# A change to a kernel

A Trainium2 kernel in Tile for eight cores. Each change is traced through the code before it is run; then its result is given, and at the end why.

## The inputs

From the reference program:

~~~python
kernel_name = 'mk_conv_seq_d2_conv_nhwc256_95fdbd'
~~~

The reference program's inputs, by name, type and shape, before any split over the cores:

~~~text
x: bfloat16 [4, 64, 256, 256]
L0_conv_z: bfloat16 [1, 256, 33]
L0_conv_Xw1: bfloat16 [33, 64]
L0_conv_Xb1: bfloat16 [64]
L0_conv_Xw2: bfloat16 [64, 64]
L0_conv_Xb2: bfloat16 [64]
L0_conv_Xw3: bfloat16 [64, 64]
L0_conv_Xb3: bfloat16 [64]
L0_conv_Xwo: bfloat16 [64, 64]
L0_conv_Xfreq: bfloat16 [1, 64]
L0_conv_Yw1: bfloat16 [33, 64]
L0_conv_Yb1: bfloat16 [64]
L0_conv_Yw2: bfloat16 [64, 64]
L0_conv_Yb2: bfloat16 [64]
L0_conv_Yw3: bfloat16 [64, 64]
L0_conv_Yb3: bfloat16 [64]
L0_conv_Ywo: bfloat16 [64, 64]
L0_conv_Yfreq: bfloat16 [1, 64]
L0_conv_bias: bfloat16 [64]
~~~

## The kernel

This version passes the check below.

~~~python
import math
import numpy as np
import ml_dtypes
import concourse.bass as bass
from concourse import mybir
from concourse.libnrt import PhysicalAddress, get_dma_mask_from_physical, logical_to_physical_core_id
BF = mybir.dt.bfloat16
F32 = mybir.dt.float32
ALU = mybir.AluOpType
ACT = mybir.ActivationFunctionType
POOL = mybir.EngineType.Pool
B, C, H, W = 4, 64, 256, 256
NCH = 8
NSAMP = -(-B * H * W // 9)
OFF = [4 * b % 9 for b in range(B)]
PW = 1160
IX = 136
MAGIC = 12582912.0
ROWS = 4096
def input_shard_spec():
    ax = ("core_a", "core_b", "hbm")
    return {
        "x": (None, ax, None, None),
        "L0_conv_Xwo": (None, ax),
        "L0_conv_Ywo": (None, ax),
        "L0_conv_bias": (ax,),
    }
def _decay_table():
    t = np.linspace(0.0, 1.0, 256).astype(np.float32)
    deltas = np.linspace(math.log(0.01) / 1.5, math.log(0.01) / 0.3, 64).astype(np.float32)
    d = np.exp(-t[None, :] * np.abs(deltas)[:, None]).astype(np.float32)
    tab = np.zeros((8, 16, 256), np.float32)
    for r in range(8):
        tab[r, 0:8] = d[8 * r:8 * r + 8] / 512.0
        tab[r, 8:16] = d[8 * r:8 * r + 8]
    return tab.reshape(128, 256)
def rev(ap, start, n):
    return bass.AP(ap.tensor, ap.offset + start, [list(ap.ap[0]), [-1, n]])
def kernel(tc, ins, outs):
    nc = tc.nc
    out = outs[0]
    x = ins["x"]
    L = lambda n: ins["L0_conv_" + n]
    dec_d = nc.inline_tensor(_decay_table(), name="decay_tab")
    idb_d = nc.inline_tensor(np.eye(128, dtype=np.float32).astype(ml_dtypes.bfloat16), name="ident_b")
    idf_np = np.zeros((64, 3, 64), np.float32)
    idf_np[:, 0] = np.eye(64)
    idf_np[:, 1] = 1.5 * np.eye(64)
    idf_np[:, 2] = 0.01 * np.eye(64)
    idf_d = nc.inline_tensor(idf_np.reshape(64, 192), name="ident_f")
    yd = [nc.dram_tensor(f"yd{b}", [NCH, H * W], BF) for b in range(B)]
    pid = nc.sync.partition_id()
    keep = tc.sbuf_pool(name="keep", bufs=1)
    keepp = keep.__enter__()
    X = [keepp.tile([128, ROWS], BF, name=f"X{b}") for b in range(B)]
    O = X
    BD = keepp.tile([128, 128], BF, name="BD")
    nb = keepp.tile([128, 1], F32, name="nb")
    psA = tc.psum_pool(name="psA", bufs=2)
    psa = psA.__enter__()
    convc = tc.sbuf_pool(name="conv", bufs=1)
    cp = convc.__enter__()
    xs = [cp.tile([128, NCH, 2, 256], BF, name=f"xs{b}") for b in range(B)]
    A = [cp.tile([128, 2, PW], BF, name=f"A{c}") for c in range(NCH)]
    TX = [cp.tile([128, 256], BF, name=f"TX{c}") for c in range(NCH)]
    TY = [cp.tile([128, 392], BF, name=f"TY{c}") for c in range(NCH)]
    XS = cp.tile([128, 9, NCH, 29], BF, name="XS")
    Cs = cp.tile([128, 8, NCH, 36], BF, name="Cs")
    Z = cp.tile([128, 9, NCH, 36], BF, name="Z")
    idx = cp.tile([128, 432], BF, name="idx")
    idb = idx[:, IX:IX + 128]
    DB = cp.tile([128, NCH, 128], BF, name="DB")
    idf = cp.tile([64, 3, 64], F32, name="idf")
    z_sb = cp.tile([128, 2, 33], BF, name="z_sb")
    zT = cp.tile([33, 256], BF, name="zT")
    W1 = cp.tile([33, 128], BF, name="W1")
    W23b = cp.tile([128, 2, 64], BF, name="W23b")
    WOb = cp.tile([128, 8], BF, name="WOb")
    W2 = cp.tile([128, 128], F32, name="W2")
    W3 = cp.tile([128, 128], F32, name="W3")
    WO = cp.tile([128, 16], F32, name="WO")
    brow = cp.tile([1, 3, 128], BF, name="brow")
    ones1 = cp.tile([1, 128], BF, name="ones1")
    fqb = cp.tile([128, 1], BF, name="fqb")
    fq = cp.tile([128, 1], F32, name="fq")
    biasb = cp.tile([1, 8], BF, name="biasb")
    biasc = cp.tile([128, 8], F32, name="biasc")
    dec = cp.tile([16, 256], F32, name="dec")
    hrev = cp.tile([16, 512], BF, name="hrev")
    G = cp.tile([64, 65], F32, name="G")
    Gall = cp.tile([64, 8, 65], F32, name="Gall")
    ones64 = cp.tile([64, 128], F32, name="ones64")
    sy, sc, gp = nc.sync, nc.scalar, nc.gpsimd
    zd = L("z") if len(L("z").shape) == 2 else L("z")[0]
    sy.dma_start(out=z_sb[:], in_=zd.rearrange("(a p) e -> p a e", p=128))
    sc.dma_start(out=idb, in_=idb_d[:, :])
    sy.dma_start(out=W1[:, 0:64], in_=L("Xw1")[:, :])
    sc.dma_start(out=W1[:, 64:128], in_=L("Yw1")[:, :])
    for l in range(3):
        for k, n in enumerate("XY"):
            gp.dma_start(out=brow[0:1, l, 64 * k:64 * k + 64], in_=L(f"{n}b{l + 1}")[None, :])
    sy.dma_start(out=fqb[0:64, :], in_=L("Xfreq").rearrange("a f -> f a"))
    sc.dma_start(out=fqb[64:128, :], in_=L("Yfreq").rearrange("a f -> f a"))
    def load_x(b, h):
        sy.dma_start(out=xs[b][:, 4 * h:4 * h + 4], in_=x[b, 4 * h:4 * h + 4].rearrange("c (k p) w -> p (c k) w", p=128))
    sc.dma_start(out=W23b[0:64, 0, :], in_=L("Xw2")[:, :])
    sc.dma_start(out=W23b[64:128, 0, :], in_=L("Yw2")[:, :])
    load_x(0, 0)
    sc.dma_start(out=W23b[0:64, 1, :], in_=L("Xw3")[:, :])
    sc.dma_start(out=W23b[64:128, 1, :], in_=L("Yw3")[:, :])
    load_x(1, 0)
    sc.dma_start(out=WOb[0:64, :], in_=L("Xwo")[:, :])
    sc.dma_start(out=WOb[64:128, :], in_=L("Ywo")[:, :])
    gp.dma_start(out=biasb[:], in_=L("bias")[None, :])
    sy.dma_start(out=dec[:], in_=dec_d[bass.ds(pid * 16, 16), :])
    load_x(2, 0)
    load_x(3, 0)
    nc.vector.memset(ones1[:], 1.0)
    nc.vector.memset(W2[:], 0.0)
    nc.vector.memset(W3[:], 0.0)
    nc.vector.memset(WO[:], 0.0)
    gp.memset(hrev[:, 256:512], 0.0)
    gp.memset(idx[:, 0:IX], 0.0)
    gp.memset(idx[:, IX + 128:432], 0.0)
    gp.memset(Z[:, 8, :, :], 1.0)
    gp.memset(Cs[:, 7, :, :], 0.0)
    for c in range(NCH):
        gp.memset(TY[c][:, 0:8], 0.0)
        gp.memset(TY[c][:, 264:392], 0.0)
        for k in range(2):
            a = A[c][:, k, :]
            gp.memset(bass.AP(a.tensor, a.offset + 256, [list(a.ap[0]), [288, 4], [1, 40]]), 0.0)
    gp.memset(ones64[:], 1.0)
    with tc.sbuf_pool(name="mlp", bufs=2) as mp:
        pz = psa.tile([33, 256], BF, name="pz", tag="m")
        for a in range(2):
            nc.tensor.transpose(pz[:, 128 * a:128 * a + 128], z_sb[:, a, :], idb)
        nc.vector.tensor_copy(zT[:], pz[:])
        nc.vector.tensor_scalar(fq[:], fqb[:], 1.0 / (2.0 * math.pi), None, ALU.mult)
        def widen(l):
            for k in range(2):
                p = slice(64 * k, 64 * k + 64)
                if l < 2:
                    nc.vector.tensor_copy((W2, W3)[l][p, p], W23b[p, l, :])
                else:
                    nc.vector.tensor_copy(WO[p, 8 * k:8 * k + 8], WOb[p, :])
        hprev = [zT[:, 0:128], zT[:, 128:256]]
        for l, Wl in enumerate((W1, W2, W3)):
            pms = []
            for f in range(2):
                pm = psa.tile([128, 128], F32, name="pm", tag="m")
                nc.tensor.matmul(pm[:], brow[0:1, l, :], ones1[:], start=True, stop=False)
                nc.tensor.matmul(pm[:], Wl[:], hprev[f], start=False, stop=True)
                pms.append(pm)
            hn = []
            for f in range(2):
                pm = pms[f]
                t = mp.tile([128, 128], F32, name="t", tag=f"t{f}")
                u = mp.tile([128, 128], F32, name="u", tag=f"u{f}")
                nf = mp.tile([128, 128], F32, name="nf", tag=f"nf{f}")
                h = mp.tile([128, 128], F32, name="h", tag=f"h{f}")
                nc.vector.tensor_scalar(t[:], pm[:], fq[:], MAGIC, ALU.mult, ALU.add)
                nc.scalar.activation(u[:], pm[:], ACT.Identity, scale=fq[:])
                nc.vector.scalar_tensor_tensor(nf[:], t[:], MAGIC, u[:], ALU.subtract, ALU.subtract)
                nc.scalar.activation(h[:], nf[:], ACT.Sin, scale=-6.283185)
                hn.append(h[:])
            hprev = hn
            widen(l)
        po = psa.tile([16, 256], F32, name="po", tag="m")
        for f in range(2):
            nc.tensor.matmul(po[:, 128 * f:128 * f + 128], WO[:], hprev[f], start=True, stop=True)
        nc.vector.tensor_tensor(rev(hrev[:, :], 255, 256), po[:], dec[:], ALU.mult)
    def strip_src(row):
        s = hrev[row:row + 1, :]
        return bass.AP(s.tensor, s.offset, [list(s.ap[0]), [1, 128], [1, 256]])
    def strip_x(c):
        sy.dma_start(out=TX[c][:], in_=strip_src(c))
    def strip_y(c):
        sy.dma_start(out=TY[c][:, 8:264], in_=strip_src(8 + c))
    strip_x(0)
    strip_x(1)
    strip_y(0)
    for c in range(2, NCH):
        strip_x(c)
        strip_y(c - 1)
        if c < 6:
            load_x(c - 2, 1)
    strip_y(NCH - 1)
    sy.dma_start(out=idf[:], in_=idf_d[:, :].rearrange("p (a s) -> p a s", a=3))
    pb = psa.tile([128, 8], F32, name="pb", tag="m")
    nc.tensor.matmul(pb[:], ones1[:], biasb[:], start=True, stop=True)
    nc.vector.tensor_copy(biasc[:], pb[:])
    for c in range(1, NCH, 2):
        gp.tensor_scalar(DB[:, c, :], idb, biasc[:, c:c + 1], None, ALU.mult)
    def sampled_x(h):
        for t in range(3):
            px = psa.tile([128, 3, 4, 29], F32, name="px", tag="c")
            for u in range(3):
                s = 3 * t + u
                for hc in range(2):
                    for b in range(B):
                        j = IX + (2 * s) % 9 - OFF[b] - 128 * hc
                        xv = xs[b][:, 4 * h, hc, :]
                        src = bass.AP(xv.tensor, xv.offset + s, [list(xv.ap[0]), [512, 4], [9, 29 if s < 4 else 28]])
                        o = px[32 * b:32 * b + 32, u, :, 0:29 if s < 4 else 28]
                        nc.tensor.matmul(o, idx[:, j:j + 280:9], src, start=(hc == 0), stop=(hc == 1))
            bb = biasc[:, 4 * h:4 * h + 4]
            for s0, s1, n in ((3 * t, min(3 * t + 3, 4), 29), (max(3 * t, 4), 3 * t + 3, 28)):
                if s1 <= s0:
                    continue
                bv = bass.AP(bb.tensor, bb.offset, [list(bb.ap[0]), [0, s1 - s0], [1, 4], [0, n]])
                nc.vector.tensor_tensor(XS[:, s0:s1, 4 * h:4 * h + 4, 0:n], px[:, s0 - 3 * t:s1 - 3 * t, :, 0:n], bv, ALU.mult)
    gp.memset(XS[:, 4:9, :, 28], 0.0)
    def stage1(c, b):
        p1 = psa.tile([128, 2, 256], F32, name="p1", tag=("s1", "s2")[b % 2])
        for wc in range(2):
            nc.tensor.matmul(p1[:, wc, :], xs[b][:, c, 0, 128 * wc:128 * wc + 128], rev(TX[c][:, :], 255, 256), start=True, stop=False)
            nc.tensor.matmul(p1[:, wc, 128:256], xs[b][:, c, 1, 128 * wc:128 * wc + 128], rev(TX[c][:, :], 255, 128), start=False, stop=True)
        o = 288 * b + OFF[b]
        if b == 3:
            nc.vector.tensor_copy(A[c][:, :, o:o + 256], p1[:])
        else:
            nc.scalar.copy(A[c][:, :, o:o + 256], p1[:])
    def sampled(c):
        pc = psa.tile([128, 9, 29], F32, name="pc", tag="c")
        ty = TY[c][:, :]
        for s in range(9):
            r = (2 * s) % 9
            for wc in range(2):
                i0 = 14 * wc
                src = bass.AP(ty.tensor, ty.offset + 8 + 255 + 128 * wc - s - 9 * i0, [list(ty.ap[0]), [-9, 29 - i0]])
                nc.tensor.matmul(pc[:, s, i0:29], A[c][:, wc, r:r + 9 * 127 + 1:9], src, start=(wc == 0), stop=(wc == 1))
        dst = Cs[:, 0:7, c, :].rearrange("p d (s i) -> p d s i", i=4)
        a = pc[:, :, 0:28].rearrange("p s (d i) -> p d s i", i=4)
        v = XS[:, :, c, 0:28].rearrange("p s (d i) -> p d s i", i=4)
        nc.vector.tensor_tensor(dst, a, v, ALU.add)
        nc.vector.tensor_tensor(Cs[:, 7, c, 0:33:4], pc[:, :, 28], XS[:, :, c, 28], ALU.add)
    sampled_x(0)
    for c in range(NCH):
        for b in range(B):
            stage1(c, b)
        if c == 3:
            sampled_x(1)
        if c > 0:
            sampled(c - 1)
    sampled(NCH - 1)
    def bulk1(b, c):
        p2 = psa.tile([128, 2, 256], F32, name="p2", tag=("s1", "s2")[c % 2])
        o = 288 * b + OFF[b]
        for e in range(2):
            nc.tensor.matmul(p2[:, e, :], A[c][:, 0, o + 128 * e:o + 128 * e + 128], rev(TY[c][:, :], 8 + 255, 256), start=True, stop=False)
            if c % 2:
                nc.tensor.matmul(p2[:, e, :], DB[:, c, :], xs[b][:, c, e], start=False, stop=False)
            nc.tensor.matmul(p2[:, e, 128:256], A[c][:, 1, o + 128 * e:o + 128 * e + 128], rev(TY[c][:, :], 8 + 255, 128), start=False, stop=True)
        y = yp.tile([128, 2, 256], BF, name="y", tag="y")
        if c % 2:
            nc.scalar.copy(y[:], p2[:])
        else:
            nc.vector.scalar_tensor_tensor(y[:], xs[b][:, c], biasc[:, c:c + 1], p2[:], ALU.mult, ALU.add)
        sy.dma_start(out=yd[b][c].rearrange("(e p w) -> p e w", e=2, w=256), in_=y[:])
    def bulk(b, c0=0, c1=NCH):
        for c in range(c0, c1):
            bulk1(b, c)
    yp_c = tc.sbuf_pool(name="yp", bufs=8)
    yp = yp_c.__enter__()
    np_c = tc.sbuf_pool(name="nsp", bufs=2)
    npl = np_c.__enter__()
    with tc.collective(replica_groups=[list(range(8))], shared_outs=[Z[:], Gall[:]] + [t[:] for t in X], sems=6) as cc:
        inc = cc.remote_dma_broadcast_einops(Z[:, 0:8], Cs[:], remote_sem=cc.sems[0], rearrange="R p S c j -> S p R c j")
        cc.wait_inc(cc.sems[0], inc, acquire=[Z[:]])
        def send_bulk(b):
            i = cc.remote_dma_broadcast_einops(X[b][:], yd[b][:, :], remote_sem=cc.sems[2 + b], rearrange="R c (S q f) -> S (q R c) f", sizes={"q": 2, "f": ROWS})
            cc.wait_inc(cc.sems[2 + b], i, acquire=[X[b][:]])
        bulk(0)
        pg = psa.tile([64, 72], F32, name="pg", tag="c")
        for j in range(36):
            nc.tensor.matmul(pg[:], Z[:, 0:8, :, j].rearrange("p r c -> p (r c)"), Z[:, 0:9, :, j].rearrange("p r c -> p (r c)"), start=(j == 0), stop=(j == 35))
        nc.scalar.copy(G[:], pg[:, 0:65])
        inc = cc.remote_dma_broadcast_einops(Gall[:], G[:], remote_sem=cc.sems[1], repeat="R p f -> S p R f")
        cc.wait_inc(cc.sems[1], inc, acquire=[Gall[:]])
        send_bulk(0)
        bulk(1)
        send_bulk(1)
        bulk(2)
        send_bulk(2)
        with tc.high_priority():
            gs = npl.tile([64, 65], F32, name="gs", tag="gs")
            nc.vector.tensor_reduce(gs[:], Gall[:].rearrange("p r f -> p f r"), mybir.AxisListType.X, ALU.add)
            cov = npl.tile([64, 64], F32, name="cov", tag="cov")
            nc.vector.scalar_tensor_tensor(cov[:], gs[:, 0:64], 1.0 / NSAMP, idf[:, 2, :], ALU.mult, ALU.add)
            mean = npl.tile([64, 1], F32, name="mean", tag="mean")
            nc.vector.tensor_scalar(mean[:], gs[:, 64:65], 1.0 / NSAMP, None, ALU.mult)
            sq = npl.tile([64, 64], F32, name="sq", tag="sq")
            rss = npl.tile([64, 1], F32, name="rss", tag="rss")
            nc.vector.scalar_tensor_tensor(sq[:], cov[:], 1.0, cov[:], ALU.mult, ALU.mult, accum_out=rss[:])
            pn = psa.tile([128, 1], F32, name="pn", tag="m")
            nc.tensor.matmul(pn[:], ones64[:], rss[:], start=True, stop=True)
            nrm = npl.tile([128, 2], F32, name="nrm", tag="nrm")
            inv = npl.tile([128, 2], F32, name="inv", tag="inv")
            nc.scalar.activation(nrm[:, 0:1], pn[:], ACT.Sqrt)
            nc.vector.reciprocal(inv[:, 0:1], nrm[:, 0:1])
            nc.scalar.activation(nrm[:, 1:2], nrm[:, 0:1], ACT.Sqrt)
            nc.vector.reciprocal(inv[:, 1:2], nrm[:, 1:2])
            Wt = npl.tile([64, 128], F32, name="Wt", tag="Wt")
            nc.vector.tensor_scalar(Wt[:, 0:64], cov[:], inv[0:64, 0:1], -0.5, ALU.mult, ALU.mult)
            Wn = npl.tile([64, 128], F32, name="Wn", tag="Wt")
            nc.vector.tensor_tensor(Wn[:, 64:128], Wt[:, 0:64], idf[:, 1, :], ALU.add)
            pw = psa.tile([64, 64], F32, name="pw0", tag="m")
            nc.tensor.matmul(pw[:], Wn[:, 64:128], Wt[:, 0:64], start=True, stop=True)
            nc.scalar.copy(Wn[:, 0:64], pw[:])
            Wt = Wn
            for it in range(1, 5):
                pT = psa.tile([64, 64], F32, name="pT", tag="m")
                nc.tensor.matmul(pT[:], idf[:, 1, :], idf[:, 0, :], start=True, stop=False)
                nc.tensor.matmul(pT[:], Wt[:, 64:128], Wt[:, 0:64], start=False, stop=True)
                T = npl.tile([64, 2, 64], F32, name="T", tag="T")
                if it < 4:
                    nc.scalar.copy(T[:, 0, :], pT[:])
                    pw = psa.tile([64, 128], F32, name="pw", tag="m")
                    nc.tensor.matmul(pw[:], T[:, 0, :], Wt[:], start=True, stop=True)
                    Wt = npl.tile([64, 128], F32, name="Wt2", tag="Wt")
                    nc.scalar.copy(Wt[:], pw[:])
                else:
                    nc.scalar.copy(T[:, 0, :], pT[:])
                    nc.vector.tensor_copy(T[:, 1, :], pT[:])
                    pw = psa.tile([128, 64], F32, name="pD", tag="m")
                    nc.tensor.matmul(pw[:], T[:].rearrange("p a f -> p (a f)"), Wt[:, 64:128], start=True, stop=True)
            Df = npl.tile([64, 2, 64], F32, name="Df", tag="Df")
            nc.vector.memset(BD[:], 0.0)
            nc.vector.tensor_scalar(BD[0:64, 0:64], pw[0:64, :], inv[0:64, 1:2], None, ALU.mult)
            nc.scalar.mul(BD[64:128, 64:128], pw[64:128, :], inv[64:128, 1:2])
            for a in range(2):
                nc.vector.tensor_scalar(Df[:, a, :], pw[0:64, :], inv[0:64, 1:2], None, ALU.mult)
            pnb = psa.tile([128, 1], F32, name="pnb", tag="m")
            nc.tensor.matmul(pnb[:], Df[:].rearrange("p a f -> p (a f)"), mean[:], start=True, stop=True)
            nc.scalar.mul(nb[:], pnb[:], -1.0)
        bulk(3)
        send_bulk(3)
    np_c.__exit__(None, None, None)
    yp_c.__exit__(None, None, None)
    convc.__exit__(None, None, None)
    def apply(b):
        for k in range(8):
            pa = psa.tile([128, 512], F32, name="pa", tag=("s1", "s2")[k % 2])
            nc.tensor.matmul(pa[:], BD[:], X[b][:, 512 * k:512 * k + 512], start=True, stop=True)
            o = O[b][:, 512 * k:512 * k + 512]
            if k % 2 == 0:
                nc.scalar.activation(o, pa[:], ACT.Identity, bias=nb[:])
            else:
                nc.vector.tensor_scalar(o, pa[:], nb[:], None, ALU.add)
    ov = out.rearrange("b c h w -> b c (h w)")
    def store(r, b, tile):
        for q in range(2):
            o = (32 * r + 16 * q) * W
            sy.dma_start(out=ov[b, :, o:o + ROWS], in_=tile[64 * q:64 * q + 64, :])
    for b in range(B):
        apply(b)
        with tc.If(pid == 0):
            store(0, b, O[b])
    with tc.sbuf_pool(name="slots", bufs=1) as slp:
        slot = [[slp.tile([128, ROWS], BF, name=f"sl{k}_{b}") for b in range(B)] for k in range(5)]
        slot += [[nc.dram_tensor(f"sd{k}_{b}", [128, ROWS], BF) for b in range(B)] for k in range(2)]
        def gather(pairs):
            outs_ = [slot[k][b][:] for _, k in pairs for b in range(B)]
            with tc.collective(replica_groups=[list(range(8))], shared_outs=outs_, sems=len(outs_)) as g:
                for arm in tc.SwitchCoreId([POOL], n=256):
                    base = arm.logical - arm.logical % 8
                    rank = arm.logical % 8
                    phys = [logical_to_physical_core_id(base + r, arm.node_id_4, trn_type="TRN2") for r in range(8)]
                    dpa = PhysicalAddress.from_phys(phys[0])
                    mask = [get_dma_mask_from_physical(phys[r], phys[0]) for r in range(8)]
                    mine = [k for r, k in pairs if r == rank]
                    for n_, (r, k) in enumerate(pairs):
                        if r != rank:
                            continue
                        for b in range(B):
                            g.remote_dma(slot[k][b][:], O[b][:], remote_sem=g.sems[n_ * B + b], pid=dpa.pnc, routing_id=dpa.rid, dma_engine_mask=mask[r])
                    if not mine:
                        g.wait_entry_barrier(synchronizes=[nb[:]])
                    if rank == 0:
                        for n_, (r, k) in enumerate(pairs):
                            for b in range(B):
                                g.wait_inc(g.sems[n_ * B + b], bin(mask[r]).count("1"), acquire=[slot[k][b][:]])
            with tc.If(pid == 0):
                for b in range(B):
                    for r, k in pairs:
                        store(r, b, slot[k][b])
        gather([(1, 0), (2, 1), (3, 2), (4, 3), (5, 4), (6, 5), (7, 6)])
    psA.__exit__(None, None, None)
    keep.__exit__(None, None, None)
~~~

## The check

Each version is built for the chip and then run in the instruction-level simulator with its race detector on. The run must end, and the outputs must be finite and agree with the reference within bounds. A version can fail by a data race, a semaphore race, a deadlock, NaN or inf, wrong values, a read of memory that it has not written, or a refusal by the build. The simulator fills memory that was never written with NaN and refuses most reads of bytes that still belong to an earlier tile. Tile gives a tile its slot at its first write; tiles of one tag take their slots in the order in which the code first writes them, while other ready work may be reordered; a deadlock over slots is found when the kernel is built.

## Change 1, to the kernel above

~~~diff
--- before.py
+++ after.py
@@ -63,8 +63,8 @@
     xs = [cp.tile([128, NCH, 2, 256], BF, name=f"xs{b}") for b in range(B)]
     A = [cp.tile([128, 2, PW], BF, name=f"A{c}") for c in range(NCH)]
     TX = [cp.tile([128, 256], BF, name=f"TX{c}") for c in range(NCH)]
-    TY = [cp.tile([128, 392], BF, name=f"TY{c}") for c in range(NCH)]
-    XS = cp.tile([128, 9, NCH, 29], BF, name="XS")
+    TY = [cp.tile([128, 424], BF, name=f"TY{c}") for c in range(NCH)]
+    XS = cp.tile([128, 9, NCH, 32], BF, name="XS")
     Cs = cp.tile([128, 8, NCH, 36], BF, name="Cs")
     Z = cp.tile([128, 9, NCH, 36], BF, name="Z")
     idx = cp.tile([128, 432], BF, name="idx")
@@ -90,6 +90,8 @@
     G = cp.tile([64, 65], F32, name="G")
     Gall = cp.tile([64, 8, 65], F32, name="Gall")
     ones64 = cp.tile([64, 128], F32, name="ones64")
+    sched = tc.manual_schedule()
+    sched.__enter__()
     sy, sc, gp = nc.sync, nc.scalar, nc.gpsimd
     zd = L("z") if len(L("z").shape) == 2 else L("z")[0]
     sy.dma_start(out=z_sb[:], in_=zd.rearrange("(a p) e -> p a e", p=128))
@@ -116,21 +118,25 @@
     load_x(2, 0)
     load_x(3, 0)
     nc.vector.memset(ones1[:], 1.0)
+    warm = cp.tile([1, 8], F32, name="warm")
+    nc.scalar.activation(warm[:], ones1[0:1, 0:8], ACT.Sin)
     nc.vector.memset(W2[:], 0.0)
     nc.vector.memset(W3[:], 0.0)
     nc.vector.memset(WO[:], 0.0)
-    gp.memset(hrev[:, 256:512], 0.0)
     gp.memset(idx[:, 0:IX], 0.0)
     gp.memset(idx[:, IX + 128:432], 0.0)
-    gp.memset(Z[:, 8, :, :], 1.0)
-    gp.memset(Cs[:, 7, :, :], 0.0)
+    gp.memset(hrev[:, 256:512], 0.0)
+    gp.memset(XS[:, :, :, 29:32], 0.0)
+    gp.memset(XS[:, 4:9, :, 0], 0.0)
     for c in range(NCH):
         gp.memset(TY[c][:, 0:8], 0.0)
-        gp.memset(TY[c][:, 264:392], 0.0)
+        gp.memset(TY[c][:, 264:424], 0.0)
         for k in range(2):
             a = A[c][:, k, :]
             gp.memset(bass.AP(a.tensor, a.offset + 256, [list(a.ap[0]), [288, 4], [1, 40]]), 0.0)
+    gp.memset(Z[:, 8, :, :], 1.0)
     gp.memset(ones64[:], 1.0)
+    gp.memset(BD[:], 0.0)
     with tc.sbuf_pool(name="mlp", bufs=2) as mp:
         pz = psa.tile([33, 256], BF, name="pz", tag="m")
         for a in range(2):
@@ -152,15 +158,14 @@
                 nc.tensor.matmul(pm[:], brow[0:1, l, :], ones1[:], start=True, stop=False)
                 nc.tensor.matmul(pm[:], Wl[:], hprev[f], start=False, stop=True)
                 pms.append(pm)
-            hn = []
+            hn, ts, us, nfs = [], [], [], []
             for f in range(2):
-                pm = pms[f]
                 t = mp.tile([128, 128], F32, name="t", tag=f"t{f}")
                 u = mp.tile([128, 128], F32, name="u", tag=f"u{f}")
+                nc.vector.tensor_scalar(t[:], pms[f][:], fq[:], MAGIC, ALU.mult, ALU.add)
+                nc.scalar.activation(u[:], pms[f][:], ACT.Identity, scale=fq[:])
                 nf = mp.tile([128, 128], F32, name="nf", tag=f"nf{f}")
                 h = mp.tile([128, 128], F32, name="h", tag=f"h{f}")
-                nc.vector.tensor_scalar(t[:], pm[:], fq[:], MAGIC, ALU.mult, ALU.add)
-                nc.scalar.activation(u[:], pm[:], ACT.Identity, scale=fq[:])
                 nc.vector.scalar_tensor_tensor(nf[:], t[:], MAGIC, u[:], ALU.subtract, ALU.subtract)
                 nc.scalar.activation(h[:], nf[:], ACT.Sin, scale=-6.283185)
                 hn.append(h[:])
@@ -173,68 +178,72 @@
     def strip_src(row):
         s = hrev[row:row + 1, :]
         return bass.AP(s.tensor, s.offset, [list(s.ap[0]), [1, 128], [1, 256]])
-    def strip_x(c):
+    def strips(c):
         sy.dma_start(out=TX[c][:], in_=strip_src(c))
-    def strip_y(c):
-        sy.dma_start(out=TY[c][:, 8:264], in_=strip_src(8 + c))
-    strip_x(0)
-    strip_x(1)
-    strip_y(0)
-    for c in range(2, NCH):
-        strip_x(c)
-        strip_y(c - 1)
-        if c < 6:
-            load_x(c - 2, 1)
-    strip_y(NCH - 1)
+        gp.dma_start(out=TY[c][:, 8:264], in_=strip_src(8 + c))
+    load_x(0, 1)
+    strips(0)
+    strips(1)
+    for c in range(2, 5):
+        load_x(c - 1, 1)
+        strips(c)
+    for c in range(5, NCH):
+        strips(c)
     sy.dma_start(out=idf[:], in_=idf_d[:, :].rearrange("p (a s) -> p a s", a=3))
     pb = psa.tile([128, 8], F32, name="pb", tag="m")
     nc.tensor.matmul(pb[:], ones1[:], biasb[:], start=True, stop=True)
     nc.vector.tensor_copy(biasc[:], pb[:])
-    for c in range(1, NCH, 2):
+    for c in range(NCH):
         gp.tensor_scalar(DB[:, c, :], idb, biasc[:, c:c + 1], None, ALU.mult)
     def sampled_x(h):
         for t in range(3):
-            px = psa.tile([128, 3, 4, 29], F32, name="px", tag="c")
+            px = psa.tile([128, 3, 4, 32], F32, name="px", tag="c")
             for u in range(3):
                 s = 3 * t + u
+                i0 = 0 if s < 4 else 1
                 for hc in range(2):
                     for b in range(B):
                         j = IX + (2 * s) % 9 - OFF[b] - 128 * hc
                         xv = xs[b][:, 4 * h, hc, :]
-                        src = bass.AP(xv.tensor, xv.offset + s, [list(xv.ap[0]), [512, 4], [9, 29 if s < 4 else 28]])
-                        o = px[32 * b:32 * b + 32, u, :, 0:29 if s < 4 else 28]
-                        nc.tensor.matmul(o, idx[:, j:j + 280:9], src, start=(hc == 0), stop=(hc == 1))
+                        src = bass.AP(xv.tensor, xv.offset + s + 252 - 9 * i0, [list(xv.ap[0]), [512, 4], [-9, 29 - i0]])
+                        nc.tensor.matmul(px[32 * b:32 * b + 32, u, :, i0:29], idx[:, j:j + 280:9], src, start=(hc == 0), stop=(hc == 1))
             bb = biasc[:, 4 * h:4 * h + 4]
-            for s0, s1, n in ((3 * t, min(3 * t + 3, 4), 29), (max(3 * t, 4), 3 * t + 3, 28)):
+            for s0, s1, i0 in ((3 * t, min(3 * t + 3, 4), 0), (max(3 * t, 4), 3 * t + 3, 1)):
                 if s1 <= s0:
                     continue
-                bv = bass.AP(bb.tensor, bb.offset, [list(bb.ap[0]), [0, s1 - s0], [1, 4], [0, n]])
-                nc.vector.tensor_tensor(XS[:, s0:s1, 4 * h:4 * h + 4, 0:n], px[:, s0 - 3 * t:s1 - 3 * t, :, 0:n], bv, ALU.mult)
-    gp.memset(XS[:, 4:9, :, 28], 0.0)
+                bv = bass.AP(bb.tensor, bb.offset, [list(bb.ap[0]), [0, s1 - s0], [1, 4], [0, 29 - i0]])
+                nc.vector.tensor_tensor(XS[:, s0:s1, 4 * h:4 * h + 4, i0:29], px[:, s0 - 3 * t:s1 - 3 * t, :, i0:29], bv, ALU.mult)
     def stage1(c, b):
         p1 = psa.tile([128, 2, 256], F32, name="p1", tag=("s1", "s2")[b % 2])
         for wc in range(2):
             nc.tensor.matmul(p1[:, wc, :], xs[b][:, c, 0, 128 * wc:128 * wc + 128], rev(TX[c][:, :], 255, 256), start=True, stop=False)
             nc.tensor.matmul(p1[:, wc, 128:256], xs[b][:, c, 1, 128 * wc:128 * wc + 128], rev(TX[c][:, :], 255, 128), start=False, stop=True)
         o = 288 * b + OFF[b]
-        if b == 3:
+        if b % 2:
             nc.vector.tensor_copy(A[c][:, :, o:o + 256], p1[:])
         else:
             nc.scalar.copy(A[c][:, :, o:o + 256], p1[:])
     def sampled(c):
-        pc = psa.tile([128, 9, 29], F32, name="pc", tag="c")
-        ty = TY[c][:, :]
-        for s in range(9):
-            r = (2 * s) % 9
-            for wc in range(2):
-                i0 = 14 * wc
-                src = bass.AP(ty.tensor, ty.offset + 8 + 255 + 128 * wc - s - 9 * i0, [list(ty.ap[0]), [-9, 29 - i0]])
-                nc.tensor.matmul(pc[:, s, i0:29], A[c][:, wc, r:r + 9 * 127 + 1:9], src, start=(wc == 0), stop=(wc == 1))
-        dst = Cs[:, 0:7, c, :].rearrange("p d (s i) -> p d s i", i=4)
-        a = pc[:, :, 0:28].rearrange("p s (d i) -> p d s i", i=4)
-        v = XS[:, :, c, 0:28].rearrange("p s (d i) -> p d s i", i=4)
-        nc.vector.tensor_tensor(dst, a, v, ALU.add)
-        nc.vector.tensor_tensor(Cs[:, 7, c, 0:33:4], pc[:, :, 28], XS[:, :, c, 28], ALU.add)
+        pc = psa.tile([128, 8, 36], F32, name="pc", tag="c")
+        for t in range(3):
+            n = (16, 4)[t == 2]
+            for k in range(3):
+                for g in range(4):
+                    s, m0 = (8, 32 * g) if t == 2 else (4 * t + g, 0)
+                    r = (2 * s) % 9
+                    if k < 2:
+                        j = 8 + 3 - s + 128 * k
+                        lhs = TY[c][:, j:j + 280:9]
+                        av = A[c][:, k, :]
+                        src = bass.AP(av.tensor, av.offset + r + 9 * m0, [list(av.ap[0]), [9 * n, 8], [9, n]])
+                    else:
+                        lhs = XS[:, s, c, :]
+                        src = idx[:, IX + m0:IX + m0 + 8 * n].rearrange("p (d j) -> p d j", d=8)
+                    nc.tensor.matmul(pc[32 * g:32 * g + 32, :, 16 * t:16 * t + n], lhs, src, start=(k == 0), stop=(k == 2))
+        if c % 2:
+            nc.vector.tensor_copy(Cs[:, :, c, :], pc[:])
+        else:
+            nc.scalar.copy(Cs[:, :, c, :], pc[:])
     sampled_x(0)
     for c in range(NCH):
         for b in range(B):
@@ -244,101 +253,28 @@
         if c > 0:
             sampled(c - 1)
     sampled(NCH - 1)
-    def bulk1(b, c):
-        p2 = psa.tile([128, 2, 256], F32, name="p2", tag=("s1", "s2")[c % 2])
-        o = 288 * b + OFF[b]
-        for e in range(2):
-            nc.tensor.matmul(p2[:, e, :], A[c][:, 0, o + 128 * e:o + 128 * e + 128], rev(TY[c][:, :], 8 + 255, 256), start=True, stop=False)
-            if c % 2:
-                nc.tensor.matmul(p2[:, e, :], DB[:, c, :], xs[b][:, c, e], start=False, stop=False)
-            nc.tensor.matmul(p2[:, e, 128:256], A[c][:, 1, o + 128 * e:o + 128 * e + 128], rev(TY[c][:, :], 8 + 255, 128), start=False, stop=True)
-        y = yp.tile([128, 2, 256], BF, name="y", tag="y")
-        if c % 2:
-            nc.scalar.copy(y[:], p2[:])
-        else:
-            nc.vector.scalar_tensor_tensor(y[:], xs[b][:, c], biasc[:, c:c + 1], p2[:], ALU.mult, ALU.add)
-        sy.dma_start(out=yd[b][c].rearrange("(e p w) -> p e w", e=2, w=256), in_=y[:])
-    def bulk(b, c0=0, c1=NCH):
-        for c in range(c0, c1):
-            bulk1(b, c)
-    yp_c = tc.sbuf_pool(name="yp", bufs=8)
-    yp = yp_c.__enter__()
-    np_c = tc.sbuf_pool(name="nsp", bufs=2)
-    npl = np_c.__enter__()
-    with tc.collective(replica_groups=[list(range(8))], shared_outs=[Z[:], Gall[:]] + [t[:] for t in X], sems=6) as cc:
-        inc = cc.remote_dma_broadcast_einops(Z[:, 0:8], Cs[:], remote_sem=cc.sems[0], rearrange="R p S c j -> S p R c j")
-        cc.wait_inc(cc.sems[0], inc, acquire=[Z[:]])
-        def send_bulk(b):
-            i = cc.remote_dma_broadcast_einops(X[b][:], yd[b][:, :], remote_sem=cc.sems[2 + b], rearrange="R c (S q f) -> S (q R c) f", sizes={"q": 2, "f": ROWS})
-            cc.wait_inc(cc.sems[2 + b], i, acquire=[X[b][:]])
-        bulk(0)
-        pg = psa.tile([64, 72], F32, name="pg", tag="c")
-        for j in range(36):
-            nc.tensor.matmul(pg[:], Z[:, 0:8, :, j].rearrange("p r c -> p (r c)"), Z[:, 0:9, :, j].rearrange("p r c -> p (r c)"), start=(j == 0), stop=(j == 35))
-        nc.scalar.copy(G[:], pg[:, 0:65])
-        inc = cc.remote_dma_broadcast_einops(Gall[:], G[:], remote_sem=cc.sems[1], repeat="R p f -> S p R f")
-        cc.wait_inc(cc.sems[1], inc, acquire=[Gall[:]])
-        send_bulk(0)
-        bulk(1)
-        send_bulk(1)
-        bulk(2)
-        send_bulk(2)
-        with tc.high_priority():
-            gs = npl.tile([64, 65], F32, name="gs", tag="gs")
-            nc.vector.tensor_reduce(gs[:], Gall[:].rearrange("p r f -> p f r"), mybir.AxisListType.X, ALU.add)
-            cov = npl.tile([64, 64], F32, name="cov", tag="cov")
-            nc.vector.scalar_tensor_tensor(cov[:], gs[:, 0:64], 1.0 / NSAMP, idf[:, 2, :], ALU.mult, ALU.add)
-            mean = npl.tile([64, 1], F32, name="mean", tag="mean")
-            nc.vector.tensor_scalar(mean[:], gs[:, 64:65], 1.0 / NSAMP, None, ALU.mult)
-            sq = npl.tile([64, 64], F32, name="sq", tag="sq")
-            rss = npl.tile([64, 1], F32, name="rss", tag="rss")
-            nc.vector.scalar_tensor_tensor(sq[:], cov[:], 1.0, cov[:], ALU.mult, ALU.mult, accum_out=rss[:])
-            pn = psa.tile([128, 1], F32, name="pn", tag="m")
-            nc.tensor.matmul(pn[:], ones64[:], rss[:], start=True, stop=True)
-            nrm = npl.tile([128, 2], F32, name="nrm", tag="nrm")
-            inv = npl.tile([128, 2], F32, name="inv", tag="inv")
-            nc.scalar.activation(nrm[:, 0:1], pn[:], ACT.Sqrt)
-            nc.vector.reciprocal(inv[:, 0:1], nrm[:, 0:1])
-            nc.scalar.activation(nrm[:, 1:2], nrm[:, 0:1], ACT.Sqrt)
-            nc.vector.reciprocal(inv[:, 1:2], nrm[:, 1:2])
-            Wt = npl.tile([64, 128], F32, name="Wt", tag="Wt")
-            nc.vector.tensor_scalar(Wt[:, 0:64], cov[:], inv[0:64, 0:1], -0.5, ALU.mult, ALU.mult)
-            Wn = npl.tile([64, 128], F32, name="Wn", tag="Wt")
-            nc.vector.tensor_tensor(Wn[:, 64:128], Wt[:, 0:64], idf[:, 1, :], ALU.add)
-            pw = psa.tile([64, 64], F32, name="pw0", tag="m")
-            nc.tensor.matmul(pw[:], Wn[:, 64:128], Wt[:, 0:64], start=True, stop=True)
-            nc.scalar.copy(Wn[:, 0:64], pw[:])
-            Wt = Wn
-            for it in range(1, 5):
-                pT = psa.tile([64, 64], F32, name="pT", tag="m")
-                nc.tensor.matmul(pT[:], idf[:, 1, :], idf[:, 0, :], start=True, stop=False)
-                nc.tensor.matmul(pT[:], Wt[:, 64:128], Wt[:, 0:64], start=False, stop=True)
-                T = npl.tile([64, 2, 64], F32, name="T", tag="T")
-                if it < 4:
-                    nc.scalar.copy(T[:, 0, :], pT[:])
-                    pw = psa.tile([64, 128], F32, name="pw", tag="m")
-                    nc.tensor.matmul(pw[:], T[:, 0, :], Wt[:], start=True, stop=True)
-                    Wt = npl.tile([64, 128], F32, name="Wt2", tag="Wt")
-                    nc.scalar.copy(Wt[:], pw[:])
-                else:
-                    nc.scalar.copy(T[:, 0, :], pT[:])
-                    nc.vector.tensor_copy(T[:, 1, :], pT[:])
-                    pw = psa.tile([128, 64], F32, name="pD", tag="m")
-                    nc.tensor.matmul(pw[:], T[:].rearrange("p a f -> p (a f)"), Wt[:, 64:128], start=True, stop=True)
-            Df = npl.tile([64, 2, 64], F32, name="Df", tag="Df")
-            nc.vector.memset(BD[:], 0.0)
-            nc.vector.tensor_scalar(BD[0:64, 0:64], pw[0:64, :], inv[0:64, 1:2], None, ALU.mult)
-            nc.scalar.mul(BD[64:128, 64:128], pw[64:128, :], inv[64:128, 1:2])
-            for a in range(2):
-                nc.vector.tensor_scalar(Df[:, a, :], pw[0:64, :], inv[0:64, 1:2], None, ALU.mult)
-            pnb = psa.tile([128, 1], F32, name="pnb", tag="m")
-            nc.tensor.matmul(pnb[:], Df[:].rearrange("p a f -> p (a f)"), mean[:], start=True, stop=True)
-            nc.scalar.mul(nb[:], pnb[:], -1.0)
-        bulk(3)
-        send_bulk(3)
-    np_c.__exit__(None, None, None)
-    yp_c.__exit__(None, None, None)
-    convc.__exit__(None, None, None)
+    nc.scalar.activation(warm[:], ones1[0:1, 0:8], ACT.Sqrt)
+    images = iter([(b, c) for b in range(B) for c in range(NCH)])
+    done = [0] * B
+    sent = [False] * B
+    def bulk(n=1, act=None):
+        for _ in range(n):
+            b, c = next(images)
+            on_act = (c % 2 == 1) if act is None else act
+            p2 = psa.tile([128, 2, 256], F32, name="p2", tag=("s1", "s2")[c % 2])
+            o = 288 * b + OFF[b]
+            for e in range(2):
+                nc.tensor.matmul(p2[:, e, :], A[c][:, 0, o + 128 * e:o + 128 * e + 128], rev(TY[c][:, :], 8 + 255, 256), start=True, stop=False)
+                if on_act:
+                    nc.tensor.matmul(p2[:, e, :], DB[:, c, :], xs[b][:, c, e], start=False, stop=False)
+                nc.tensor.matmul(p2[:, e, 128:256], A[c][:, 1, o + 128 * e:o + 128 * e + 128], rev(TY[c][:, :], 8 + 255, 128), start=False, stop=True)
+            y = yp.tile([128, 2, 256], BF, name="y", tag="y")
+            if on_act:
+                nc.scalar.copy(y[:], p2[:])
+            else:
+                nc.vector.scalar_tensor_tensor(y[:], xs[b][:, c], biasc[:, c:c + 1], p2[:], ALU.mult, ALU.add)
+            (sy if b < 2 else gp).dma_start(out=yd[b][c].rearrange("(e p w) -> p e w", e=2, w=256), in_=y[:])
+            done[b] += 1
     def apply(b):
         for k in range(8):
             pa = psa.tile([128, 512], F32, name="pa", tag=("s1", "s2")[k % 2])
@@ -348,15 +284,103 @@
                 nc.scalar.activation(o, pa[:], ACT.Identity, bias=nb[:])
             else:
                 nc.vector.tensor_scalar(o, pa[:], nb[:], None, ALU.add)
+    yp_c = tc.sbuf_pool(name="yp", bufs=8)
+    yp = yp_c.__enter__()
+    np_c = tc.sbuf_pool(name="nsp", bufs=2)
+    npl = np_c.__enter__()
+    with tc.collective(replica_groups=[list(range(8))], shared_outs=[Z[:], Gall[:]] + [t[:] for t in X], sems=6) as cc:
+        inc = cc.remote_dma_broadcast_einops(Z[:, 0:8], Cs[:], remote_sem=cc.sems[0], rearrange="R p S c j -> S p R c j")
+        cc.wait_inc(cc.sems[0], inc, acquire=[Z[:]])
+        def send_bulk(b):
+            sent[b] = True
+            i = cc.remote_dma_broadcast_einops(X[b][:], yd[b][:, :], remote_sem=cc.sems[2 + b], rearrange="R c (S q f) -> S (q R c) f", sizes={"q": 2, "f": ROWS})
+            cc.wait_inc(cc.sems[2 + b], i, acquire=[X[b][:]])
+        bulk(7)
+        pg = psa.tile([64, 72], F32, name="pg", tag="c")
+        for j in range(36):
+            nc.tensor.matmul(pg[:], Z[:, 0:8, :, j].rearrange("p r c -> p (r c)"), Z[:, 0:9, :, j].rearrange("p r c -> p (r c)"), start=(j == 0), stop=(j == 35))
+        nc.scalar.copy(G[:], pg[:, 0:65])
+        inc = cc.remote_dma_broadcast_einops(Gall[:], G[:], remote_sem=cc.sems[1], repeat="R p f -> S p R f")
+        cc.wait_inc(cc.sems[1], inc, acquire=[Gall[:]])
+        bulk(5)
+        send_bulk(0)
+        gs = npl.tile([64, 65], F32, name="gs", tag="gs")
+        nc.vector.tensor_reduce(gs[:], Gall[:].rearrange("p r f -> p f r"), mybir.AxisListType.X, ALU.add)
+        cov = npl.tile([64, 64], F32, name="cov", tag="cov")
+        nc.vector.scalar_tensor_tensor(cov[:], gs[:, 0:64], 1.0 / NSAMP, idf[:, 2, :], ALU.mult, ALU.add)
+        sq = npl.tile([64, 64], F32, name="sq", tag="sq")
+        rss = npl.tile([64, 1], F32, name="rss", tag="rss")
+        nc.vector.scalar_tensor_tensor(sq[:], cov[:], 1.0, cov[:], ALU.mult, ALU.mult, accum_out=rss[:])
+        pn = psa.tile([128, 1], F32, name="pn", tag="m")
+        nc.tensor.matmul(pn[:], ones64[:], rss[:], start=True, stop=True)
+        bulk(1, act=False)
+        nrm = npl.tile([128, 2], F32, name="nrm", tag="nrm")
+        inv = npl.tile([128, 2], F32, name="inv", tag="inv")
+        nc.scalar.activation(nrm[:, 0:1], pn[:], ACT.Sqrt)
+        nc.vector.reciprocal(inv[:, 0:1], nrm[:, 0:1])
+        Wt = npl.tile([64, 128], F32, name="Wt", tag="Wt")
+        nc.vector.tensor_scalar(Wt[:, 0:64], cov[:], inv[0:64, 0:1], -0.5, ALU.mult, ALU.mult)
+        Wn = npl.tile([64, 128], F32, name="Wn", tag="Wt")
+        nc.vector.tensor_tensor(Wn[:, 64:128], Wt[:, 0:64], idf[:, 1, :], ALU.add)
+        pw = psa.tile([64, 64], F32, name="pw0", tag="m")
+        nc.tensor.matmul(pw[:], Wn[:, 64:128], Wt[:, 0:64], start=True, stop=True)
+        nc.scalar.copy(Wn[:, 0:64], pw[:])
+        mean = npl.tile([64, 1], F32, name="mean", tag="mean")
+        nc.vector.tensor_scalar(mean[:], gs[:, 64:65], 1.0 / NSAMP, None, ALU.mult)
+        bulk(1, act=False)
+        Wt = Wn
+        for it in range(1, 5):
+            pT = psa.tile([64, 64], F32, name="pT", tag="m")
+            nc.tensor.matmul(pT[:], idf[:, 1, :], idf[:, 0, :], start=True, stop=False)
+            nc.tensor.matmul(pT[:], Wt[:, 64:128], Wt[:, 0:64], start=False, stop=True)
+            T = npl.tile([64, 2, 64], F32, name="T", tag="T")
+            nc.scalar.copy(T[:, 0, :], pT[:])
+            if it < 4:
+                bulk(1, act=False)
+                pw = psa.tile([64, 128], F32, name="pw", tag="m")
+                nc.tensor.matmul(pw[:], T[:, 0, :], Wt[:], start=True, stop=True)
+                Wt = npl.tile([64, 128], F32, name="Wt2", tag="Wt")
+                nc.scalar.copy(Wt[:], pw[:])
+                if it == 1:
+                    nc.scalar.activation(nrm[:, 1:2], nrm[:, 0:1], ACT.Sqrt)
+                    nc.vector.reciprocal(inv[:, 1:2], nrm[:, 1:2])
+                bulk(1, act=False)
+                if done[1] == 8 and not sent[1]:
+                    send_bulk(1)
+            else:
+                nc.vector.tensor_copy(T[:, 1, :], pT[:])
+                pw = psa.tile([128, 64], F32, name="pD", tag="m")
+                nc.tensor.matmul(pw[:], T[:].rearrange("p a f -> p (a f)"), Wt[:, 64:128], start=True, stop=True)
+        Df = npl.tile([64, 2, 64], F32, name="Df", tag="Df")
+        nc.vector.tensor_scalar(BD[0:64, 0:64], pw[0:64, :], inv[0:64, 1:2], None, ALU.mult)
+        nc.scalar.mul(BD[64:128, 64:128], pw[64:128, :], inv[64:128, 1:2])
+        nc.vector.tensor_scalar(Df[:, 0, :], pw[0:64, :], inv[0:64, 1:2], None, ALU.mult)
+        nc.scalar.mul(Df[:, 1, :], pw[0:64, :], inv[0:64, 1:2])
+        pnb = psa.tile([128, 1], F32, name="pnb", tag="m")
+        nc.tensor.matmul(pnb[:], Df[:].rearrange("p a f -> p (a f)"), mean[:], start=True, stop=True)
+        nc.scalar.mul(nb[:], pnb[:], -1.0)
+        apply(0)
+        for b in range(B):
+            bulk(8 - done[b])
+            if not sent[b]:
+                send_bulk(b)
+        apply(1)
+    np_c.__exit__(None, None, None)
+    yp_c.__exit__(None, None, None)
+    convc.__exit__(None, None, None)
     ov = out.rearrange("b c h w -> b c (h w)")
     def store(r, b, tile):
         for q in range(2):
             o = (32 * r + 16 * q) * W
             sy.dma_start(out=ov[b, :, o:o + ROWS], in_=tile[64 * q:64 * q + 64, :])
-    for b in range(B):
-        apply(b)
-        with tc.If(pid == 0):
-            store(0, b, O[b])
+    apply(2)
+    apply(3)
+    with tc.If(pid == 0):
+        for b in range(B):
+            for h in range(2):
+                dst = ov[b, :, 0:2 * ROWS].rearrange("c (q f) -> q c f", q=2)[:, :, 2048 * h:2048 * h + 2048]
+                sy.dma_start(out=dst, in_=O[b][:, 2048 * h:2048 * h + 2048])
+    sched.__exit__(None, None, None)
     with tc.sbuf_pool(name="slots", bufs=1) as slp:
         slot = [[slp.tile([128, ROWS], BF, name=f"sl{k}_{b}") for b in range(B)] for k in range(5)]
         slot += [[nc.dram_tensor(f"sd{k}_{b}", [128, ROWS], BF) for b in range(B)] for k in range(2)]
~~~

### Trace

1. The hunks in diff order.
 - `TY` grows from 392 to 424 columns, and the `XS` innermost dimension from 29 to 32.
 - `sched = tc.manual_schedule()` opens before the first DMA.
 - The prologue adds `warm`, moves the memsets of `Z[:, 8]` and `hrev`, drops the `Cs[:, 7]` memset, adds `XS` memsets and moves the `BD` memset to Pool.
 - The MLP loop is only regrouped.
 - The strips put X on `sy` and Y on `gp`; the second-half loads are reordered. `DB` is built for all `c`.
 - `sampled_x` now has a reversed column order. `stage1` alternates engines by `b % 2`.
 - `sampled` becomes matmuls into `pc[128, 8, 36]`, with `XS` added by an identity matmul.
 - `bulk` becomes an iterator and is woven through the Newton chain. `y` stores for b>=2 go on `gp`.
 - `apply(0)` and `apply(1)` move inside the collective; `apply(2)` and `apply(3)` follow the pool exits. Core 0's stores use a new access pattern.

2. PSUM space. The tags are still m, c, s1 and s2 with `bufs=2`, which is 8 tiles of at most one bank. `px` is 3*4*32*4 = 1536 bytes and `pc` is 8*36*4 = 1152 bytes. Both fit 2 KiB, so the eight banks are not exceeded.

3. Does the stationary slice `TY[c][:, j:j + 280:9]` stay inside written bytes?
 - The slice has 32 columns, the last at j+279. With `j = 8 + 3 - s + 128 * k`, the extremes are j=3 (s=8, k=0) and j=139 (s=0, k=1), whose last column is 418, below 424.
 - Columns 0:8 and 264:424 are memset by Pool, and 8:264 come from the strip. Every column has a writer.

4. Are the values the same as before? The old column was 263+128wc-s-9i. With i'=28-i it is 11+128k-s+9i', which is the new one. Padding columns i'=29..31 at k=0 begin at 272-s >= 264, and at k=1 at 400-s, so all are zeros. At i'=0 with s>=4, k=1 the column 139-s holds strip data, and the old index 28 read the same column 263+128-s-252. The result is therefore unchanged.

5. The moving operand `A`. For t<2 it is r+9*(16d+j), at most 8+9*127 = 1151 < 1160. For t=2, m0 = 32g and n=4, so m runs 32g+4d+j up to 127. The output block `pc[32g:32g+32, :, 16t:16t+n]` has shape [32, 8, n], matching the moving [8, n]. The three blocks cover 16+16+4 = 36 columns, so `Cs[:, :, c, :]` is copied whole and no memset of it is missed.

6. Does a `start` in one group destroy another? The Trainium skill's PSUM page says a first matmul clears bits over the bank in the quadrants it writes, not data. In quadrant g the order is t=0 with k=0,1,2, then t=1, then t=2. Each sum is complete before the next start in its quadrant, and the other quadrants are separate. In `px`, quadrant b finishes hc=0,1 for u before u+1 starts. No partial sum is lost.

7. `XS` contents. `src` starts at s+252-9*i0 with step -9: s=3 starts at 255 and s=8 with i0=1 at 251; both end at column s. DVE writes i0:29. Pool zeroes 29:32 everywhere and index 0 for s=4..8. The identity matmul reads all 32 columns, every one written. The moving slice `idx[:, IX + m0:IX + m0 + 8 * n]` runs from 136 to at most 264, exactly the identity. For t=1 the splits are (3,4,0) and (4,6,1), so the unwritten `px` column 0 of s=4,5 is never read.

8. Does the sample layout suit the Gram matrix? It sums over partitions, S and j, and every channel uses the same mapping of (i, m) to (p, S, j). Zero rows add nothing, so the sum keeps the same samples.

9. Under in-order issue, can slots lock up?
 - Tag `Wt` holds two: `Wt` and `Wn`. The first `Wt2` needs the old `Wt` free, whose last reader, `pw0`, is earlier. At it=2 `Wn` was last read in it=1.
 - `m` holds pT and pw in turn; pD and pnb are the last pair. The two `pm` tiles are read before the next layer asks for slots.
 - `y` has eight slots, and each store follows its write. Every release precedes its next demand.

10. Queue order on Pool, where the b>=2 `y` stores now sit behind the collective calls.
 - Counts: 7+5 = 12 before `send_bulk(0)`, 13 and 14 before the loop, 16 at the end of it=1, giving `done[1] == 8` and `send_bulk(1)`. It=2 and it=3 bring 20. The final loop gives bulk(4), send 2, bulk(8), send 3.
 - Could a wait for X[1] hold image 17's store that some core needs first? X[1] needs only yd[1], whose stores are on `sy` and precede it on every core. Z and Gall sends likewise come before everything that waits for them. No cycle appears.

11. `apply(0)` overwrites X[0] inside the collective. `send_bulk(0)` ended with `cc.wait_inc(..., acquire=[X[b][:]])`, so the full contribution has landed before the first matmul, and each 512-column write follows its own matmul's read. Nothing sends from or to X[0] later in that collective. `apply(1)` is also behind its acquire.

12. `BD`: Pool zeroes it in the prologue, and the two diagonal blocks are written later, before `apply`; the off-diagonals stay zero. `inv[:, 1:2]` is made at it=1, before its uses. `Df[:, 1]` on ScalarE reads PSUM and writes SBUF, which is legal. `warm` reads `ones1` after its memset.

13. Strip DMAs on `gp` do not transpose, so the software queue may carry them. Loads (1,1)..(3,1) and (0,1) cover all batches before channel 4.

14. Core 0's store has [2, 64, 2048] against [128, 2048]. Element counts agree at 262144, and order q, c, f gives partition 64q+c, offset q*4096+2048h, as `store(0, ...)` had. Does the rank difference matter? `load_x` already pairs [128, 4, 2, 256] with [128, 8, 256], so such pairs build.

15. Weighing. The riskiest new access is the 32-column stationary read of `TY` and `XS`; the memsets `TY[c][:, 264:424]` and `XS[:, :, :, 29:32]` close it. The in-place apply is closed by the acquire. What remains is how `manual_schedule` treats the collective and `If`, which no printed line settles. No fault was found, so a pass is the forecast.

Verdict before the run: it passes the check (chance of passing: 75 in 100).

### Result

The version passed the check.

## Why change 1 passed

A near version read memory that it had not written, or went out of bounds:

~~~text
concourse.bass_interp.WorkerFailure: Worker process crashed during simulation: 1 (exit code 1), 2 (exit code 1), 3 (exit code 1), 4 (exit code 1), 5 (exit code 1), 6 (exit code 1), 7 (exit code 1), 8 (exit code 1)
Worker 1 raised RuntimeError: Attempt to read data for sbuf tensor X1_100 (id: 7) accessed memory that's uninitialized
(The other workers' errors are in this exception's `raised`, and on stderr.)
~~~

From that version to this one:

~~~diff
--- before.py
+++ after.py
@@ -257,4 +257,5 @@
     images = iter([(b, c) for b in range(B) for c in range(NCH)])
     done = [0] * B
+    sent = [False] * B
     def bulk(n=1, act=None):
         for _ in range(n):
@@ -292,4 +293,5 @@
         cc.wait_inc(cc.sems[0], inc, acquire=[Z[:]])
         def send_bulk(b):
+            sent[b] = True
             i = cc.remote_dma_broadcast_einops(X[b][:], yd[b][:, :], remote_sem=cc.sems[2 + b], rearrange="R c (S q f) -> S (q R c) f", sizes={"q": 2, "f": ROWS})
             cc.wait_inc(cc.sems[2 + b], i, acquire=[X[b][:]])
@@ -343,7 +345,7 @@
                     nc.scalar.activation(nrm[:, 1:2], nrm[:, 0:1], ACT.Sqrt)
                     nc.vector.reciprocal(inv[:, 1:2], nrm[:, 1:2])
-                if done[1] == 8 and done[2] == 0:
+                bulk(1, act=False)
+                if done[1] == 8 and not sent[1]:
                     send_bulk(1)
-                bulk(1, act=False)
             else:
                 nc.vector.tensor_copy(T[:, 1, :], pT[:])
@@ -360,6 +362,6 @@
         apply(0)
         for b in range(B):
-            if done[b] < 8:
-                bulk(8 - done[b])
+            bulk(8 - done[b])
+            if not sent[b]:
                 send_bulk(b)
         apply(1)
~~~

The easiest place to break was the broadcast that fills `X[1]`, since images, sends and the Newton loop now share counters. `bulk(7)`, `bulk(5)` and two single calls make 14 images before the loop. Iteration 1 makes images 15 and 16, so `done[1] == 8` holds just when `if done[1] == 8 and not sent[1]:` is tested, and `send_bulk(1)` runs there. If it had not, `if not sent[b]:` in the final loop would still send it before `apply(1)`.

The near version tested `done[1] == 8 and done[2] == 0` between the two calls of an iteration. In iteration 1 it saw `done[1]` at 7; in iteration 2 one image of batch 2 was already made, so `done[2]` was 1. The test never held. Its final loop put the send under `if done[b] < 8:`, which is false for batch 1. No core pushed `X[1]`, and no wait was declared for it. `cc.wait_inc` holds no engine by itself; it declares a coming count that later reads of the acquired buffer wait for, so without it nothing held the read back and nothing hung. The message names a read of `sbuf tensor X1_100` that is uninitialized; the reader is very likely the matmul of `apply(1)`, though the message names no instruction.

The rule comes from code and message: nothing but the broadcast in `send_bulk(b)` fills `X[b]` before `apply(b)` reads it. The pass settles nothing about the chip.

The trace in hindsight. The forecast was right. Step 10 decided it: its counts 12, 14, 16 and 20, with `send_bulk(1)` at the end of iteration 1 and sends 2 and 3 in the final loop, recount correctly. Step 11 adds why an apply may read after its acquire. Step 15 ranked the stationary read of `TY` and `XS` as riskiest, where the near run shows the send of `X[1]` was the fragile spot. The simulator pass settles step 15's open doubt about `manual_schedule` with the collective and `If`, and step 14's about the differing ranks, for this build and run.

To carry over. When sends are triggered by progress counters inside an unrolled loop, count the counters at each test and confirm that every buffer gets its one send before its first read, including when the test falls between two increments.
